# A change to a kernel

A Trainium2 kernel in Tile for eight cores. Each change is traced through the code before it is run; then its result is given, and at the end why.

## The inputs

From the reference program:

~~~python
kernel_name = 'mk_adj_resnorm_d4_adj_128_351ec7'
~~~

The reference program's inputs, by name, type and shape, before any split over the cores:

~~~text
x: bfloat16 [4096, 128]
adj: bfloat16 [4096, 4096]
L0_gnn_W: bfloat16 [128, 128]
L0_gnn_a: bfloat16 [256, 1]
L1_gnn_W0: bfloat16 [3, 128, 256]
L1_gnn_b0: bfloat16 [256]
L1_gnn_W1: bfloat16 [3, 256, 128]
L1_gnn_b1: bfloat16 [128]
L2_gnn_weight: bfloat16 [128, 128]
L2_gnn_att_src: bfloat16 [1, 4, 32]
L2_gnn_att_dst: bfloat16 [1, 4, 32]
L2_gnn_bias: bfloat16 [128]
L3_gnn_W_self: bfloat16 [128, 128]
L3_gnn_W_neigh: bfloat16 [128, 128]
~~~

## The kernel

This version passes the check below. Parts that the changes do not touch are left out, as marked.

~~~python
import concourse.bass as bass
import concourse.tile as tile
from concourse import mybir
from concourse.masks import make_identity
from contextlib import ExitStack
A = mybir.AluOpType
AF = mybir.ActivationFunctionType
AX = mybir.AxisListType
BF = mybir.dt.bfloat16
F32 = mybir.dt.float32
I32 = mybir.dt.int32
RG = [list(range(8))]
EPS = 1e-5
SAFE = 60.0
# ... lines 15 to 68 stand in the diff
    out = outs[0]
    def sync_dep(later, earlier):
        tc.add_manual_dep(later.ins if hasattr(later, "ins") else later, (earlier.ins if hasattr(earlier, "ins") else earlier).name,
                          mybir.DependencyInfo(mybir.DependencyClass.Sync, mybir.DependencyReason.DATA), reason="order")
    es = ExitStack()
    with es:
        man = es.enter_context(ExitStack())
        man.enter_context(tc.manual_schedule())
# ... lines 77 to 91 stand in the diff
        nc.scalar.dma_start(out=a2[:], in_=ins["L0_gnn_a"][:, :].rearrange("(k p) o -> p (k o)", p=128))
        pid = nc.sync.partition_id()
        base = pid * 512
        xo = eP.tile([128, 4, 128], BF, name="xo")
        nc.sync.dma_start(out=xo[:], in_=x[bass.ds(base, 512), :].rearrange("(p b) f -> p b f", b=4))
        adjT = big.tile([128, 32, 512], BF, name="adjT")
        posT = big.tile([128, 32, 512], BF, name="posT")
        adjC = big.tile([128, 32, 512], BF, name="adjC")
        A2 = posT
        adjrow_v = adj[bass.ds(base, 512), :].rearrange("(p b) j -> p b j", b=4)
        rows = [adjC[:, 4 * i:4 * i + 4, :].rearrange("p c f -> p (c f)") for i in range(8)]
        def load_row(i):
            return nc.sync.dma_start(out=rows[i], in_=adjrow_v[:, i // 2, (i % 2) * 2048:(i % 2 + 1) * 2048])
        ident = const.tile([128, 128], BF, name="ident")
        make_identity(nc, ident[:])
        nc.scalar.preload_act_table_set("natural_log_exp_and_others")
        ones_row = const.tile([1, 512], BF, name="ones_row")
        nc.vector.memset(ones_row[:], 1.0)
        zrow = const.tile([1, 128], BF, name="zrow")
        nc.vector.memset(zrow[:], 0.0)
        m32 = const.tile([128, 32], BF, name="m32")
        sel = const.tile([128, 5], F32, name="sel")
        def zero_bank(bank, n):
            nc.tensor.matmul(bank[:, 0:n], zrow[:], ones_row[:, 0:n], start=True, stop=False)
# ... lines 116 to 122 stand in the diff
        exB = const.tile([128, NE], BF, name="exB")
        ex = [t.rearrange("p (r b f) -> p r b f", r=8, b=4) for t in (exA[:, 0:NE], exB[:], exA[:, NE:2 * NE])]
        ev2 = exA.rearrange("p (r b f) -> p r b f", r=8, b=4)
        ev2f = exA32[:].rearrange("p (r b f) -> p r b f", r=8, b=4)
# ... lines 127 to 133 stand in the diff
        for i in range(3):
            load_row(i)
        sem_i = [0]
        def send(dst, src, acq, pat="R p f -> S p R f"):
            s = cc.sems[sem_i[0]]
            sem_i[0] += 1
            inc = cc.remote_dma_broadcast_einops(dst, src, remote_sem=s, repeat=pat)
            cc.wait_inc(s, inc, acquire=[acq])
        tW = tp("tW")
        nc.tensor.transpose(tW[:, 0:128], W[:], ident[:])
        WT = eP.tile([128, 128], BF, name="WT")
        nc.vector.tensor_copy(WT[:], tW[:, 0:128])
        pWa = mm("pWa")
        nc.tensor.matmul(pWa[:, 0:2], WT[:], a2[:], start=True, stop=True)
        wahl = const.tile([128, 4], BF, name="wahl")
        nc.vector.tensor_copy(wahl[:, 0:2], pWa[:, 0:2])
        nc.vector.tensor_tensor(wahl[:, 2:4], pWa[:, 0:2], wahl[:, 0:2], A.subtract)
        tX = tp("tX")
        for b in range(4):
            nc.tensor.transpose(tX[:, b * 128:(b + 1) * 128], xo[:, b, :], ident[:])
        xT = eP.tile([128, 4, 128], BF, name="xT")
        nc.vector.tensor_copy(xT[:].rearrange("p b f -> p (b f)"), tX[:, 0:512])
        pU = mm("pU")
        for b in range(4):
            nc.tensor.matmul(pU[:, b * 4:b * 4 + 4], xT[:, b, :], wahl[:], start=True, stop=True)
        u32 = const.tile([128, 4, 2], F32, name="u32")
        nc.vector.tensor_reduce(u32[:], pU[:, 0:16].rearrange("p (b k t) -> p b t k", b=4, k=2), AX.X, A.add)
# ... lines 161 to 166 left out
        lastU = nc.vector.tensor_tensor(miUv[:, :, :, 1], u32[:], miUv[:, :, :, 0], A.subtract)
        send(evU[:], miU[:], evU[:], "R p b f -> S p R b f")
        nc.vector.tensor_tensor(m32[:], ident[:, 0:32], ident[:, 32:64], A.add)
        nc.vector.tensor_tensor(m32[:], m32[:], ident[:, 64:96], A.add)
        nc.vector.tensor_tensor(m32[:], m32[:], ident[:, 96:128], A.add)
        m4 = m32[:, 0:4].rearrange("p (t k) -> p t k", k=2)
        nc.vector.tensor_tensor(sel[:, 0:2], m4[:, :, 0], m4[:, :, 1], A.add)
        nc.vector.tensor_copy(sel[:, 2:3], m32[:, 4:5])
        nc.vector.tensor_copy(sel[:, 3:5], m32[:, 0:2])
        sync_dep(load_row(3), lastU)
        for i in range(4, 8):
            load_row(i)
        ones_col = const.tile([128, 1], BF, name="ones_col")
        nc.vector.memset(ones_col[:], 1.0)
        epst = const.tile([128, 1], F32, name="epst")
        nc.vector.memset(epst[:], EPS)
        def cload(name, shape, ap, eng=nc.sync):
            t = (wL if name in ("W0", "b0r", "b1r") else const).tile(shape, BF, name=name)
# ... lines 185 to 196 left out
        Ws = cload("Ws", [128, 128], ins["L3_gnn_W_self"][:, :])
        Wn = cload("Wn", [128, 128], ins["L3_gnn_W_neigh"][:, :])
        negc = const.tile([128, 4], F32, name="negc")
        hw = eP.tile([128, 4, 128], F32, name="hw")
        ngs = {}
        def tr_half(i):
            b, hf = i // 2, i % 2
            bs = slice(b * 128, (b + 1) * 128)
            rv = rows[i].rearrange("p (r q k) -> p r k q", r=4, k=4)
            for q in range(2):
                t = tp("tA")
                c0 = hf * 16 + q * 8
                for k in range(8):
                    c = c0 + k
                    nc.tensor.transpose(t[:, k * 128:(k + 1) * 128], rv[:, c // 4 - 4 * hf, c % 4, :], ident[:])
# ... lines 212 to 215 left out
                else:
                    nc.scalar.copy(dst, src)
        def mk(i):
            b, hf = i // 2, i % 2
            bs = slice(b * 128, (b + 1) * 128)
            ng = ngp.tile([128, 16, 128], BF, name="ng", bufs=3)
            ngs[i] = ng
            cs = slice(hf * 16, hf * 16 + 16)
# ... lines 224 to 226 left out
        ngx = tc.sbuf_pool(name="ngp", bufs=1, reuse_waits="tile")
        ngp = ngx.__enter__()
        def l0a_half(i):
            b, hf = i // 2, i % 2
            bs = slice(b * 128, (b + 1) * 128)
            if hf == 0:
                accL[b] = mm(f"acc{b}")
                zero_bank(accL[b], 128)
            acc = accL[b]
            for k in range(16):
# ... lines 237 to 239 left out
                nc.tensor.matmul(o, posU[:, c, :], posT[:, c, bs], start=False, stop=False, tile_position=(0, 32 * t))
            for k in range(16):
# ... lines 242 to 244 left out
                nc.tensor.matmul(o, negU[:, c, :], ngs[i][:, k, :], start=False, stop=(c >= 28), tile_position=(0, 32 * t))
        asbs, pe3s = {}, {}
        def asb_(b):
            asbs[b] = wk.tile([128, 128], F32, name="asb", bufs=2)
            nc.vector.tensor_copy(asbs[b][:], accL[b][:, 0:128])
        def pe3_(b):
            pe3s[b] = mm(f"pe3_{b}")
            nc.tensor.matmul(pe3s[b][:, 0:3], asbs[b][:], sel[:, 0:3], start=True, stop=True)
        def ech(b):
            e3 = wk.tile([128, 3], F32, name="e3")
            nc.scalar.activation(e3[:], pe3s[b][:, 0:3], AF.Copy, scale=0.2)
            e8 = wk.tile([128, 2], F32, name="e8")
            nc.scalar.activation(e8[:], pe3s[b][:, 0:2], AF.Relu, scale=0.8)
            e2t = wk.tile([128, 2], F32, name="e2t")
            nc.gpsimd.tensor_tensor(e2t[:], e3[:, 0:2], e8[:], A.add)
            e2l = e2t[:]
            ec = wk.tile([128, 1], F32, name="ec")
            nc.gpsimd.tensor_scalar(ec[:], e2l[:, 0:1], SAFE, -SAFE, A.min, A.max)
            w1 = wk.tile([128, 1], F32, name="w1")
            nc.scalar.activation(w1[:], ec[:], AF.Exp)
            nc.scalar.activation(mi[0][:, b, 0:128], hw[:, b, :], AF.Copy, scale=w1[:, 0:1])
            nc.scalar.copy(mi[0][:, b, 128:129], w1[:])
            ehl = mi[0][:, b, 130:134].rearrange("p (t k) -> p t k", k=2)
            nc.gpsimd.tensor_copy(ehl[:, :, 0], e2l)
            nc.gpsimd.tensor_tensor(ehl[:, :, 1], e2l, ehl[:, :, 0], A.subtract)
            f2 = wk.tile([128, 2], F32, name="f2")
            nc.gpsimd.tensor_scalar(f2[:, 0:1], e2l[:, 0:1], SAFE, None, A.is_gt)
            nc.gpsimd.tensor_scalar(f2[:, 1:2], e2l[:, 0:1], -SAFE, None, A.is_lt)
            nc.gpsimd.tensor_tensor(mi[0][:, b, 129:130], f2[:, 0:1], f2[:, 1:2], A.add)
            nc.gpsimd.tensor_copy(negc[:, b:b + 1], e3[:, 2:3])
            send(ex[0][:, :, b, :], mi[0][:, b, :], ex[0][:, :, b, :])
# ... lines 276 to 284 left out
        pH = mm("pH")
        for b in range(4):
            nc.tensor.matmul(pH[:, b * 128:(b + 1) * 128], xT[:, b, :], W[:], start=True, stop=True)
        nc.scalar.copy(hw[:].rearrange("p b f -> p (b f)"), pH[:])
# ... lines 289 to 319 left out
        ngx.__exit__(None, None, None)
        def prod(acc, src, width=128, pre=False, after=None, lhs=None, tail=2, flip=True):
            after = after or {}
            def one(b, r, q, st, sp):
                c = 4 * r + q
                a_ = adjT[:, c, b * 128:(b + 1) * 128]
                if flip:
                    return nc.tensor.matmul(acc[b][:, 0:width], a_, src(r, q), start=st, stop=sp)
                return nc.tensor.matmul(acc[b][:, 0:width], src(r, q), a_, start=st, stop=sp)
            first = {}
            for q in range(4 - tail):
                for r in range(8):
                    for b in range(4):
                        m = one(b, r, q, (not pre) and q == 0 and r == 0, False)
                        if r == 0 and b == 0:
                            first[q] = m
                if ("q", q) in after:
                    after["q", q](first[q])
            for b in range(4):
                for q in range(4 - tail, 4):
                    for r in range(8):
                        one(b, r, q, False, q == 3 and r == 7)
                    if (b, q) in after:
                        after[b, q]()
        adjC_v = adj[:, bass.ds(base, 512)].rearrange("(r p b) m -> p r b m", r=8, b=4)
        def load_C(rs_, gate):
            for r in rs_:
                d = nc.sync.dma_start(out=adjC[:, r * 4:(r + 1) * 4, :], in_=adjC_v[:, r, :, :])
                sync_dep(d, gate)
        def square(rs_):
            for r in rs_:
                nc.vector.tensor_tensor(A2[:, r * 4:(r + 1) * 4, :], adjC[:, r * 4:(r + 1) * 4, :], adjC[:, r * 4:(r + 1) * 4, :], A.mult)
        def ln_block(y, dst, mv, rs, b):
            ln_stats(y, mv, b)
            return ln_norm(y, dst, mv, rs, b)
        def ln_stats(y, mv, b):
            st = wk.tile([128, 6], F32, name="st")
            nc.vector.bn_stats(st[:], y)
            nc.vector.bn_aggr(mv[:, b, :], st[:])
        def ln_norm(y, dst, mv, rs, b, eng=None):
            lnv = wk.tile([128, 1], F32, name="lnv")
            nc.scalar.activation(lnv[:], mv[:, b, 1:2], AF.Ln, bias=epst[:, 0:1])
            nc.scalar.activation(rs[:, b:b + 1], lnv[:], AF.Exp, scale=-0.5)
            return (eng or nc.vector).tensor_scalar(dst, y, mv[:, b, 0:1], rs[:, b:b + 1], A.subtract, A.mult)
        def ln_tiles(nm):
            return (const.tile([128, 4, 2], F32, name="mv" + nm), const.tile([128, 4], F32, name="rs" + nm))
        def own_T(src, d, name):
            t = tp("t" + name)
            for b in range(4):
                nc.tensor.transpose(t[:, b * 128:(b + 1) * 128], src(b), ident[:])
            nc.vector.tensor_copy(d[:], t[:, 0:512])
        accs = [mm(f"n0_{b}") for b in range(4)]
        pden = mm("pden")
        rd = const.tile([128, 4], F32, name="rd")
        flg = const.tile([1, 1], I32, name="flg")
        badb = const.tile([128, 1], BF, name="badb")
        y0 = eP.tile([128, 4, 128], F32, name="y0")
        pden2 = mm("pden2")
        pdv = pden2[:, 0:8].rearrange("p (b k) -> p b k", k=2)
        dsb = eP.tile([128, 512], F32, name="dsb")
        def den_mm(q):
            if q == 0:
                zero_bank(pden, 512)
            for r in range(8):
                t = r % 4
                nc.tensor.matmul(pden[32 * t:32 * t + 2, :], ex[0][:, r, q, 128:130], posT[:, 4 * r + q, :],
                                 start=False, stop=(q == 3 and r >= 4), tile_position=(0, 32 * t))
# ... lines 387 to 391 left out
        def derived():
            global_["Wd0"] = Wd0 = wL.tile([128, 256], BF, name="Wd0")
            nc.vector.tensor_tensor(Wd0[:], W0[:, 0, :], W0[:, 2, :], A.subtract)
            global_["W02"] = W02 = wL.tile([128, 256], BF, name="W02")
            nc.vector.tensor_scalar(W02[:], W0[:, 2, :], 2.0, None, A.mult)
            global_["V"] = V = wL.tile([128, 2, 3, 128], BF, name="V")
            nc.vector.tensor_scalar(V[:, :, 0, :], W1[:, :, 2, :], 2.0, None, A.mult)
            nc.vector.tensor_copy(V[:, :, 1, :], W1[:, :, 1, :])
            nc.vector.tensor_tensor(V[:, :, 2, :], W1[:, :, 0, :], W1[:, :, 2, :], A.subtract)
            hm = const.tile([128, 4], BF, name="hm")
            nc.vector.tensor_reduce(hm[:], ident[:].rearrange("p (h k) -> p h k", h=4), AX.X, A.max)
            asd = const.tile([128, 8], BF, name="asd")
            af = const.tile([128, 2], F32, name="af")
            nc.vector.tensor_copy(af[:, 0:1], ats[:])
            nc.vector.tensor_copy(af[:, 1:2], atd[:])
            nc.vector.tensor_scalar(asd[:, 0:4], hm[:], af[:, 0:1], None, A.mult)
            nc.vector.tensor_scalar(asd[:, 4:8], hm[:], af[:, 1:2], None, A.mult)
            pv = mm("pv")
            nc.tensor.matmul(pv[:, 0:8], L2w[:], asd[:], start=True, stop=True)
            tw = tp("tw")
            nc.tensor.transpose(tw[:, 0:128], L2w[:], ident[:])
            global_["HW2"] = HW2 = const.tile([128, 140], BF, name="HW2")
            nc.vector.tensor_copy(HW2[:, 0:128], tw[:, 0:128])
            for k, m_ in enumerate((-0.8, 1.0, 0.2)):
# ... lines 416 to 421 stand in the diff
            nc.scalar.copy(bib[:], pb[:, 0:128])
        global_ = {}
        def exact_attention():
            with tc.sbuf_pool(name="fb", bufs=1) as fb:
                scr = posT[:].rearrange("p c f -> p (c f)").bitcast(F32).rearrange("p (t c m) -> p t c m", t=2, c=8)
                S, T1 = scr[:, 0], scr[:, 1]
                P = fb.tile([128, 8, 512], BF, name="P")
                xf = fb.tile([128, 8, 4, 128], BF, name="xf")
                nc.sync.dma_start(out=xf[:], in_=x[:, :].rearrange("(r p b) f -> p r b f", r=8, b=4))
                ee = fb.tile([128, 2, 32], F32, name="ee")
                exv = exA[:, 0:NE].rearrange("p (c f) -> p c f", f=PW0)
                for t in range(2):
                    nc.vector.tensor_tensor(ee[:, t, :], exv[:, :, 130 + 2 * t], exv[:, :, 131 + 2 * t], A.add)
                i32 = fb.tile([128, 128], F32, name="i32")
                nc.vector.tensor_copy(i32[:], ident[:])
# ... lines 437 to 444 left out
                pA, pB, pC = mm("fpA"), mm("fpB"), mm("fpC")
                def scores(k):
                    At = adjT[:, 8 * k:8 * k + 8, :]
                    eb = [ee[:, t, 8 * k:8 * k + 8].unsqueeze(2).to_broadcast([128, 8, 512]) for t in range(2)]
                    nc.vector.scalar_tensor_tensor(S, At, 0.0, eb[0], A.is_gt, A.mult)
                    nc.vector.scalar_tensor_tensor(T1, At, 0.0, eb[1], A.is_lt, A.mult)
                    nc.vector.tensor_tensor(S, S, T1, A.add)
                    nc.vector.tensor_scalar(T1, At, 0.0, -9e15, A.is_equal, A.mult)
                    nc.vector.tensor_tensor(S, S, T1, A.add)
                for k in range(4):
                    scores(k)
                    dst = mx if k == 0 else dg
                    nc.vector.tensor_reduce(dst[:], S.rearrange("p c m -> p m c"), AX.X, A.max)
# ... lines 458 to 461 left out
                nc.vector.tensor_reduce(m4[:], pA[:].rearrange("p (b j) -> p b j", b=4), AX.X, A.max)
                for b in range(4):
                    nc.vector.tensor_scalar(dg[:, b * 128:(b + 1) * 128], i32[:], m4[:, b:b + 1], None, A.mult)
                nc.tensor.matmul(pA[:], o32[:], dg[:], start=True, stop=True)
                nc.vector.tensor_copy(mx[:], pA[:])
                for k in range(4):
                    scores(k)
                    nc.vector.tensor_tensor(S, S, mx[:].unsqueeze(1).to_broadcast([128, 8, 512]), A.subtract)
                    nc.scalar.activation(P[:], S, AF.Exp)
                    for c in range(8):
                        nc.tensor.matmul(pB[:], obf[:], P[:, c, :], start=(k == 0 and c == 0), stop=(k == 3 and c == 7))
                    nc.vector.tensor_tensor(P[:], P[:], adjT[:, 8 * k:8 * k + 8, :], A.mult)
                    for c in range(8):
                        nc.tensor.matmul(pC[:], xf[:, 2 * k + c // 4, c % 4, :], P[:, c, :], start=(k == 0 and c == 0), stop=(k == 3 and c == 7))
                nc.vector.reciprocal(mx[:], pB[:])
                nc.vector.tensor_tensor(zT[:], pC[:], mx[:], A.mult)
                for b in range(4):
                    nc.tensor.matmul(pA[:, b * 128:(b + 1) * 128], zT[:, b * 128:(b + 1) * 128], W[:], start=True, stop=True)
                nc.vector.tensor_tensor(yx[:].rearrange("p b f -> p (b f)"), yx[:].rearrange("p b f -> p (b f)"), pA[:], A.add)
                nc.vector.memset(rd[:], 0.0)
        def guard():
            bad = wk.tile([128, 4], F32, name="bad")
            nc.vector.tensor_tensor(bad[:], pdv[:, :, 1], negc[:], A.add)
            bad1 = wk.tile([128, 1], F32, name="bad1")
            nc.vector.tensor_reduce(bad1[:], bad[:], AX.X, A.add)
            nc.vector.tensor_copy(badb[:], bad1[:])
            nc.vector.tensor_scalar(rd[:], pdv[:, :, 0], 1e-37, None, A.max)
            nc.vector.reciprocal(rd[:], rd[:])
        def guard2():
            pf = pden2[:, 8:9]
            nc.tensor.matmul(pf[0:1, 0:1], ones_col[:], badb[:], start=True, stop=True)
            nc.vector.tensor_scalar(flg[:], pf[0:1, 0:1], 0.0, None, A.is_gt)
        def take_guard():
            rv = nc.values_load(flg[0:1, 0:1], min_val=0, max_val=1)
            with tc.If(rv > 0):
                exact_attention()
        def dens(first):
            load_C((0, 1, 2, 3), first)
            derived()
            for q in range(4):
# ... lines 502 to 517 stand in the diff
        l1x = tc.sbuf_pool(name="l1", bufs=1, reuse_waits="tile")
        l1 = l1x.__enter__()
        x1T = l1.tile([128, 512], BF, name="x1T")
        Y1T = l1.tile([128, 512], BF, name="Y1T")
        Y2T = l1.tile([128, 512], BF, name="Y2T")
        hT = l1.tile([128, 2, 512], BF, name="hT")
        accs = [mm(f"n1_{b}") for b in range(4)]
# ... lines 525 to 537 stand in the diff
        def q1_2(first):
            load_C((6, 7), first)
            own_T(lambda b: Y1[:, b, 0:128], Y1T, "Y1T")
            for b in range(4):
                phb[b] = mm(f"ph{b}")
                bs = slice(b * 128, (b + 1) * 128)
                for h in range(2):
                    hs = slice(h * 128, (h + 1) * 128)
                    o = phb[b][:, hs]
                    nc.tensor.matmul(o, b0r[:, hs], ones_row[:, 0:128], start=(h == 0), stop=False)
                    nc.tensor.matmul(o, Wd0[:, hs], x1T[:, bs], start=False, stop=False)
                    nc.tensor.matmul(o, W0[:, 1, hs], Y1T[:, bs], start=False, stop=False)
        def fin2a(b):
            bs = slice(b * 128, (b + 1) * 128)
            nc.vector.tensor_copy(Y2T[:, bs], accs2[b][:, 0:128])
        Es = {}
        def fin2b(b):
            bs = slice(b * 128, (b + 1) * 128)
            pv_ = phb[b][:, 0:256].rearrange("p (h m) -> p h m", h=2)
            for h in range(2):
                nc.tensor.matmul(pv_[:, h, :], W02[:, h * 128:(h + 1) * 128], Y2T[:, bs], start=False, stop=(h == 1))
            E = wk.tile([128, 2, 128], F32, name="E")
            nc.scalar.activation(E[:], pv_, AF.Relu, scale=-1.0)
            nc.scalar.activation(E[:], E[:], AF.Exp, scale=-1.0)
            Es[b] = (E, pv_)
        def fin2h(b):
            E, pv_ = Es[b]
            nc.vector.scalar_tensor_tensor(hT[:, :, b * 128:(b + 1) * 128], E[:], -1.0, pv_, A.add, A.max)
        accs3 = [None] * 4
        def fin2c(b):
            bs = slice(b * 128, (b + 1) * 128)
            pt = mm(f"pt{b}")
            for h in range(2):
                nc.tensor.matmul(pt[:, 0:128], hT[:, h, bs], V[:, h, 0, :], start=(h == 0), stop=(h == 1))
            mark[b] = nc.vector.tensor_copy(T2[:, b, 0:128], pt[:, 0:128])
            send(ex[0][:, :, b, 0:128], T2[:, b, 0:128], ex[0][:, :, b, 0:128])
        def pre(k):
            def f(b):
                accs3[b] = mm(f"n{k}_{b}")
                if k == 4:
                    nc.tensor.matmul(accs3[b][:, 0:128], ones_row[:, 0:128], b1r[:], start=True, stop=False)
                for h in range(2):
                    nc.tensor.matmul(accs3[b][:, 0:128], hT[:, h, b * 128:(b + 1) * 128], V[:, h, k - 2, :], start=(h == 0 and k == 3), stop=False)
            return f
        square((3, 4, 5))
        prod(accs2, lambda r, q: ex[2][:, r, q, 0:128], flip=False, after={("q", 1): q1_2,
# ... lines 584 to 595 left out
        square((6, 7))
        accs = list(accs3)
        Q = mi[1]
        def fin3(b, accs=accs):
            mark[b] = nc.vector.tensor_copy(Q[:, b, 0:128], accs[b][:, 0:128])
            send(ex[1][:, :, b, 0:128], Q[:, b, 0:128], ex[1][:, :, b, 0:128])
        prod(accs, lambda r, q: ex[0][:, r, q, 0:128], pre=True, after={
             (0, 3): lambda: fin3(0), (1, 3): lambda: fin3(1), (2, 3): lambda: fin3(2), (3, 3): lambda: fin3(3)})
        pre4 = pre(4)
        for b in range(4):
            pre4(b)
        accs = list(accs3)
        mv1, rs1 = ln_tiles("1")
# ... lines 609 to 614 stand in the diff
            E4 = wk.tile([128, 128], F32, name="E4")
            nc.scalar.activation(E4[:], accs[b][:, 0:128], AF.Relu, scale=-1.0)
            nc.scalar.activation(E4[:], E4[:], AF.Exp, scale=-1.0)
            y = wk.tile([128, 128], F32, name="y")
            nc.vector.scalar_tensor_tensor(y[:], E4[:], -1.0, accs[b][:, 0:128], A.add, A.max)
            y2 = wk.tile([128, 128], F32, name="y2", bufs=4)
            nc.vector.tensor_tensor(y2[:], y[:], x1k[:, b, :], A.add)
            ln_stats(y2[:], mv1, b)
            ys[b] = y2
        def fin4n(b):
            ln_norm(ys[b][:], x2[:, b, :], mv1, rs1, b)
        def fin4b(b):
            t = tp("tx2")
            nc.tensor.transpose(t[:, 0:128], x2[:, b, :], ident[:])
            nc.scalar.copy(x2T[:, b, :], t[:, 0:128])
        def fin4c(b):
            ph = mm("phs")
            nc.tensor.matmul(ph[:, 0:140], x2T[:, b, :], HW2[:], start=True, stop=True)
            pd = mm("pd")
            for h in range(4):
                nc.tensor.matmul(pd[:, h * 128:(h + 1) * 128], vdb[:, h, :], x2T[:, b, :], start=True, stop=True)
# ... lines 636 to 648 stand in the diff
        pds = {}
        def fin4d(b):
            nc.scalar.activation(Dv[:, b], pds[b][:].rearrange("p (h m) -> p h m", h=4), AF.Exp, scale=0.8)
        prod(accs, lambda r, q: ex[1][:, r, q, 0:128], pre=True, after={
             (0, 3): lambda: fin4a(0), (1, 3): lambda: (fin4a(1), fin4n(0)), (2, 3): lambda: (fin4a(2), fin4n(1)),
             (3, 3): lambda: (fin4a(3), fin4b(0), fin4n(2))})
        fin4c(0)
        fin4b(1)
        fin4n(3)
        fin4c(1)
        fin4d(0)
        fin4b(2)
        fin4c(2)
        fin4d(1)
# ... lines 663 to 804 stand in the diff
~~~

## The check

Each version is built for the chip and then run in the instruction-level simulator with its race detector on. The run must end, and the outputs must be finite and agree with the reference within bounds. A version can fail by a data race, a semaphore race, a deadlock, NaN or inf, wrong values, a read of memory that it has not written, or a refusal by the build. The simulator fills memory that was never written with NaN and refuses most reads of bytes that still belong to an earlier tile. Tile gives a tile its slot at its first write; tiles of one tag take their slots in the order in which the code first writes them, while other ready work may be reordered; a deadlock over slots is found when the kernel is built.

## Change 1, to the kernel above

~~~diff
--- before.py
+++ after.py
@@ -15,54 +15,56 @@
 ET = mybir.EngineType
 def input_shard_spec():
     return {}
+NA = 20
 def l2_plan():
-    order = []
-    for k in range(16):
-        order += [(k // 8 * 2, k % 8), (k // 8 * 2 + 1, k % 8)]
-    TG, TA, TT, TP = 1.3, 2.83, 1.135, 4.0
-    dve = act = pool = 0.0
-    act_q = [c for c in order if c[0] % 2 == 1]
-    dve_q = [c for c in order if c[0] % 2 == 0]
-    act_q, extra = act_q[:-1], act_q[-1:]
-    dve_q += extra
+    act_q = [(q, r) for q in (1, 2, 3) for r in range(8)][:NA]
+    dve_q = [(0, r) for r in range(8)] + [(q, r) for q in (1, 2, 3) for r in range(8)][NA:]
+    TG, TA, TT, TP = 1.3, 0.92, 1.14, 4.05
+    end = 41.0
     ev = []
     ready = []
-    act_t = 0.0
-    for c in act_q:
-        act_t += TA
-        ready.append((act_t, c))
-        ev.append((act_t - TA, "GA", c))
-        ev.append((act_t, "den", c, "a"))
+    t = 1.5
+    free = [0.0, 0.0]
+    for i, c in enumerate(act_q):
+        if i % 4 == 0:
+            ev.append((max(0.0, t - 2.5 * (i > 0)), "st", c, i // 4))
+            t += 0.5
+        for k in range(2):
+            ev.append((free[k] + 0.001 * k, "arg", c, k, i))
+            ev.append((t, "GA", c, k))
+            t += TA
+            free[k] = t
+        ready.append((t, c))
+        ev.append((t + 0.3, "den", c, "a"))
+    dve = pool = 0.0
     left = 32
     pend = []
     while left:
         due = [r for r in ready if r[0] <= dve]
         if pend:
             c, g = pend.pop(0)
-            if pool <= dve and left > 3:
+            if pool <= dve + 1.0 and max(pool, dve) + TP < end:
                 st = max(pool, dve)
                 pool = st + TP
                 ev.append((st, "TP", c))
-                ev.append((pool, "num", c, g))
+                ev.append((pool + 0.3, "num", c, g))
             else:
                 ev.append((dve, "TD", c))
                 dve += TT
-                ev.append((dve, "num", c, g))
+                ev.append((dve + 0.3, "num", c, g))
             left -= 1
         elif due:
-            t, c = due[0]
+            pend.append((due[0][1], "a"))
             ready.remove(due[0])
-            pend.append((c, "a"))
         elif dve_q:
             c = dve_q.pop(0)
             ev.append((dve, "GD", c))
             dve += TG
-            ev.append((dve, "den", c, "d"))
+            ev.append((dve + 0.3, "den", c, "d"))
             pend.append((c, "d"))
         else:
             dve = min(r[0] for r in ready)
-    ev = sorted(ev, key=lambda e: e[0])
-    return ev
+    return sorted(ev, key=lambda e: e[0])
 def kernel(tc, ins, outs):
     nc = tc.nc
     x, adj = ins["x"], ins["adj"]
@@ -77,15 +79,16 @@
         const = es.enter_context(tc.sbuf_pool(name="const", bufs=1))
         big = es.enter_context(tc.sbuf_pool(name="big", bufs=1))
         wk = es.enter_context(tc.sbuf_pool(name="wk", bufs=3))
-        ps = es.enter_context(tc.psum_pool(name="ps", bufs=1))
+        psx = tc.psum_pool(name="ps", bufs=1)
+        PS = [psx.__enter__()]
         wLx = tc.sbuf_pool(name="wl1", bufs=1, reuse_waits="tile")
         wL = wLx.__enter__()
         ePx = tc.sbuf_pool(name="early", bufs=1, reuse_waits="tile")
         eP = ePx.__enter__()
         def mm(name):
-            return ps.tile([128, 512], F32, name=name, tag="mm", bufs=8)
+            return PS[0].tile([128, 512], F32, name=name, tag="mm", bufs=8)
         def tp(name):
-            return ps.tile([128, 1024], BF, name=name, tag="mm", bufs=8)
+            return PS[0].tile([128, 1024], BF, name=name, tag="mm", bufs=8)
         W = const.tile([128, 128], BF, name="W")
         a2 = const.tile([128, 2], BF, name="a2")
         nc.scalar.dma_start(out=W[:], in_=ins["L0_gnn_W"][:, :])
@@ -116,7 +119,7 @@
         evU = const.tile([128, 8, 4, 4], BF, name="evU")
         miU = const.tile([128, 4, 4], BF, name="miU")
         PW0 = 134
-        PW2 = 284
+        PW2 = 292
         NE = 32 * PW0
         exA32 = const.tile([128, 16 * PW2], F32, name="exA")
         exA = exA32[:].bitcast(BF)
@@ -127,7 +130,8 @@
         mi = [const.tile([128, 4, PW0], BF, name=f"mi{i}") for i in range(3)]
         miPf = const.tile([128, 4, PW2 // 2], F32, name="miP")
         mi2 = miPf[:].bitcast(BF)
-        W2N = [144, 284, 144, 284]
+        W2N = [144, 292, 292, 292]
+        nc.vector.memset(mi2[:, :, 144:160], 0.0)
         NS = 1 + 4 * 8
         cctx = tc.collective(replica_groups=RG, shared_outs=[evU[:], exA32[:], exB[:], adjC[:, 0:8, :]], sems=NS)
         cc = cctx.__enter__()
@@ -416,6 +420,9 @@
                 nc.vector.tensor_scalar(HW2[:, 128 + 4 * k:132 + 4 * k], pv[:, 0:4], m_, None, A.mult)
             global_["vdb"] = vdb = const.tile([128, 4, 128], BF, name="vdb")
             nc.vector.tensor_copy(vdb[:], pv[:, 4:8].unsqueeze(2).to_broadcast([128, 4, 128]))
+            global_["vdx"] = vdx = const.tile([128, 4, 32], BF, name="vdx")
+            nc.vector.memset(vdx[:], 0.0)
+            nc.vector.tensor_copy(vdx[:, :, 0:2], pv[:, 4:8].unsqueeze(2).to_broadcast([128, 4, 2]))
             pb = mm("pb")
             nc.tensor.matmul(pb[:, 0:128], ones_row[:, 0:128], bir[:], start=True, stop=True)
             global_["bib"] = bib = const.tile([128, 128], F32, name="bib")
@@ -502,16 +509,18 @@
                 den_mm(q)
         mv0, rs0 = ln_tiles("0")
         x1 = mi[1]
+        nc.gpsimd.memset(x1[:, :, 128:129], 1.0)
+        rgd = const.tile([128, 4], F32, name="rgd")
         mark = {}
         def fin0(b):
             nc.vector.scalar_tensor_tensor(y0[:, b, :], accs[b][:, 0:128], rd[:, b:b + 1], yx[:, b, :], A.mult, A.add)
             ln_stats(y0[:, b, :], mv0, b)
         def fin0n(b):
             ln_norm(y0[:, b, :], x1[:, b, 0:128], mv0, rs0, b)
-            send(ex[1][:, :, b, 0:128], x1[:, b, 0:128], ex[1][:, :, b, 0:128])
+            send(ex[1][:, :, b, 0:129], x1[:, b, 0:129], ex[1][:, :, b, 0:129])
         prod(accs, lambda r, q: ex[0][:, r, q, 0:128], after={("q", 1): dens, (0, 3): lambda: (den_sum(), guard()),
              (1, 2): guard2, (1, 3): lambda: (take_guard(), fin0(0), fin0(1), fin0n(0)), (2, 3): lambda: (fin0(2), fin0n(1)), (3, 3): lambda: (fin0(3), fin0n(2), fin0n(3))})
-        Wd0, W02, V, HW2, vdb, bib = (global_[k] for k in ("Wd0", "W02", "V", "HW2", "vdb", "bib"))
+        Wd0, W02, V, HW2, vdb, vdx, bib = (global_[k] for k in ("Wd0", "W02", "V", "HW2", "vdb", "vdx", "bib"))
         x1k = const.tile([128, 4, 128], BF, name="x1k")
         nc.gpsimd.tensor_copy(x1k[:], x1[:, :, 0:128])
         ePx.__exit__(None, None, None)
@@ -525,13 +534,15 @@
         Y1 = mi[2]
         def fin1(b):
             mark[b] = nc.vector.tensor_copy(Y1[:, b, 0:128], accs[b][:, 0:128])
+            nc.vector.tensor_scalar(rgd[:, b:b + 1], accs[b][:, 128:129], 1.0, None, A.max)
             send(ex[2][:, :, b, 0:128], Y1[:, b, 0:128], ex[2][:, :, b, 0:128])
         def q1_1(first):
             load_C((4, 5), first)
             own_T(lambda b: x1[:, b, 0:128], x1T, "x1T")
         square((0, 1, 2))
-        prod(accs, lambda r, q: ex[1][:, r, q, 0:128], after={("q", 1): q1_1,
+        prod(accs, lambda r, q: ex[1][:, r, q, 0:129], width=129, after={("q", 1): q1_1,
              (0, 3): lambda: fin1(0), (1, 3): lambda: fin1(1), (2, 3): lambda: fin1(2), (3, 3): lambda: fin1(3)})
+        nc.vector.reciprocal(rgd[:], rgd[:])
         accs2 = [mm(f"n2_{b}") for b in range(4)]
         phb = [None] * 4
         T2 = mi[0]
@@ -609,6 +620,7 @@
         x2 = const.tile([128, 4, 128], BF, name="x2")
         x2T = const.tile([128, 4, 128], BF, name="x2T")
         D = const.tile([128, 4, 512], BF, name="D")
+        Mv = const.tile([128, 512], BF, name="Mv")
         Dv = D[:].rearrange("p h (m g) -> p g h m", g=4)
         ys = {}
         def fin4a(b):
@@ -636,13 +648,16 @@
             sc = miPf[:, b, 64:76]
             e12 = wk.tile([128, 12], F32, name="e12")
             nc.scalar.activation(e12[:], ph[:, 128:140], AF.Exp)
-            nc.gpsimd.tensor_copy(sc[:, 0:8], e12[:, 0:8])
             nc.vector.tensor_copy(mi2[:, b, 0:128], ph[:, 0:128])
             if W2N[b] > 144:
-                nc.gpsimd.tensor_scalar(sc[:, 8:12], e12[:, 8:12], -1.0, None, A.mult)
-                nc.gpsimd.tensor_copy(mi2[:, b, 152:156], e12[:, 8:12])
-                nc.vector.tensor_tensor(mi2[:, b, 156:284].rearrange("p (h f) -> p h f", h=4), ph[:, 0:128].rearrange("p (h f) -> p h f", h=4),
+                p16 = mi2[:, b, 144:160].rearrange("p (h k) -> p h k", k=4)
+                nc.gpsimd.tensor_copy(mi2[:, b, 160:164], e12[:, 8:12])
+                nc.gpsimd.tensor_copy(p16[:, :, 0], e12[:, 4:8])
+                nc.gpsimd.tensor_scalar(p16[:, :, 2], mi2[:, b, 160:164], -1.0, None, A.mult)
+                nc.gpsimd.tensor_tensor(p16[:, :, 1], e12[:, 4:8], p16[:, :, 0], A.subtract)
+                nc.vector.tensor_tensor(mi2[:, b, 164:292].rearrange("p (h f) -> p h f", h=4), ph[:, 0:128].rearrange("p (h f) -> p h f", h=4),
                                         e12[:, 8:12].unsqueeze(2).to_broadcast([128, 4, 32]), A.mult)
+            nc.gpsimd.tensor_copy(sc[:, 0:8], e12[:, 0:8])
             w_ = W2N[b]
             send(ev2f[:, :, b, 0:w_ // 2], miPf[:, b, 0:w_ // 2], ev2f[:, :, b, 0:w_ // 2])
             pds[b] = pd
@@ -663,142 +678,185 @@
         fin4b(3)
         fin4c(3)
         fin4d(2)
+        pdx = mm("pdx")
+        nc.tensor.matmul(pdx[:], vdx[:].rearrange("p h k -> p (h k)"), x2T[:].rearrange("p b f -> p (b f)"), start=True, stop=True)
         fin4d(3)
+        nc.scalar.activation(Mv[:].rearrange("p (m g) -> p g m", g=4), pdx[:].rearrange("p (g m) -> p g m", g=4), AF.Exp, scale=0.8)
         x2b = const.tile([128, 4, 128], F32, name="x2b")
         l1x.__exit__(None, None, None)
         wLx.__exit__(None, None, None)
         l2 = es.enter_context(tc.sbuf_pool(name="l2", bufs=1, reuse_waits="tile"))
-        pdn = mm("pdn")
-        pnm = mm("pnm")
-        pfx = mm("pfx")
+        psx.__exit__(None, None, None)
+        ps2x = tc.psum_pool(name="ps2", bufs=1, reuse_waits="tile")
+        ps2 = ps2x.__enter__()
+        pdn, pnm, pfx, pst = (ps2.tile([128, 512], F32, name=n) for n in ("pdn", "pnm", "pfx", "pst"))
+        pair = [ps2.tile([128, 1024], F32, name=f"pair{k}") for k in range(2)]
         ev = l2_plan()
-        pe_ev = [e for e in ev if e[1] in ("den", "num")]
-        dens_ = [e for e in pe_ev if e[1] == "den"]
-        nums = [e for e in pe_ev if e[1] == "num"]
+        dens_ = [e for e in ev if e[1] == "den"]
+        nums = [e for e in ev if e[1] == "num"]
         fixes = [e for e in dens_ if e[3] == "a"]
+        stc = [e[2] for e in ev if e[1] == "arg" and e[3] == 0]
         pn_first = [True]
         Gs, Ts = {}, {}
-        Gb = [l2.tile([128, 4, 512], BF, name=f"G{i}") for i in range(6)]
+        Gb = [l2.tile([128, 4, 512], BF, name=f"G{i}") for i in range(5)]
         Tb = [l2.tile([128, 4, 512], BF, name=f"T{i}") for i in range(5)]
+        St = l2.tile([128, NA, 128], BF, name="St")
         nc.gpsimd.tensor_tensor(x2b[:], x2[:], bib[:].unsqueeze(1).to_broadcast([128, 4, 128]), A.add)
-        if True:
-            for e in ev:
-                q, r = e[2]
-                c = 4 * r + q
-                sc = ev2f[:, r, q, 64:76]
-                if e[1] in ("GA", "GD"):
-                    G = Gb[len(Gs) % len(Gb)]
-                    Gs[c] = G[:]
+        def newG(c):
+            if c not in Gs:
+                Gs[c] = Gb[len(Gs) % len(Gb)][:]
+            return Gs[c]
+        for e in ev:
+            q, r = e[2]
+            c = 4 * r + q
+            sc = ev2f[:, r, q, 64:76]
+            if e[1] == "st":
+                i0 = 4 * e[3]
+                grp = stc[i0:i0 + 4]
+                for j, (q_, r_) in enumerate(grp):
                     for h in range(4):
-                        if e[1] == "GD":
-                            nc.vector.tensor_scalar(G[:, h, :], D[:, h, :], sc[:, h:h + 1], sc[:, 4 + h:5 + h], A.max, A.mult)
-                        else:
-                            nc.scalar.activation(G[:, h, :], D[:, h, :], AF.Relu, scale=sc[:, 4 + h:5 + h], bias=sc[:, 8 + h:9 + h])
-                elif e[1] in ("TD", "TP"):
-                    Tt = Tb[len(Ts) % len(Tb)]
-                    Ts[c] = Tt
-                    (nc.gpsimd if e[1] == "TP" else nc.vector).tensor_tensor(
-                        Tt[:], Gs[c], A2[:, c, :].unsqueeze(1).to_broadcast([128, 4, 512]), A.mult)
-                elif e[1] == "den":
-                    first, last = e is dens_[0], e is dens_[-1]
-                    adC = adjC[:, c, :].rearrange("p (m g) -> p g m", g=4)
-                    Gv = Gs[c].rearrange("p h (m g) -> p g h m", g=4)
+                        nc.tensor.matmul(pst[32 * h:32 * h + 32, j * 128:(j + 1) * 128], ev2[:, r_, q_, 144 + 4 * h:176 + 4 * h], ident[:],
+                                         start=True, stop=True, tile_position=(0, 32 * h))
+                n = len(grp)
+                nc.scalar.copy(St[:, i0:i0 + n, :], pst[:, 0:n * 128].rearrange("p (c f) -> p c f", f=128))
+            elif e[1] == "arg":
+                for h in (2 * e[3], 2 * e[3] + 1):
+                    nc.tensor.matmul(pair[e[3]][:, (h % 2) * 512:(h % 2 + 1) * 512], St[32 * h:32 * h + 4, e[4], :], Mv[32 * h:32 * h + 4, :],
+                                     start=True, stop=True, tile_position=(32 * h, 0))
+            elif e[1] == "GA":
+                G = newG(c)
+                nc.scalar.activation(G[:, 2 * e[3]:2 * e[3] + 2, :], pair[e[3]][:].rearrange("p (h m) -> p h m", h=2), AF.Relu)
+            elif e[1] == "GD":
+                G = newG(c)
+                for h in range(4):
+                    nc.vector.tensor_scalar(G[:, h, :], D[:, h, :], sc[:, h:h + 1], sc[:, 4 + h:5 + h], A.max, A.mult)
+            elif e[1] in ("TD", "TP"):
+                Tt = Tb[len(Ts) % len(Tb)]
+                Ts[c] = Tt
+                (nc.gpsimd if e[1] == "TP" else nc.vector).tensor_tensor(
+                    Tt[:], Gs[c], A2[:, c, :].unsqueeze(1).to_broadcast([128, 4, 512]), A.mult)
+            elif e[1] == "den":
+                first, last = e is dens_[0], e is dens_[-1]
+                adC = adjC[:, c, :].rearrange("p (m g) -> p g m", g=4)
+                Gv = Gs[c].rearrange("p h (m g) -> p g h m", g=4)
+                for g in range(4):
+                    for t in range(4):
+                        nc.tensor.matmul(pdn[32 * t:32 * t + 32, g * 128:(g + 1) * 128].rearrange("p (h m) -> p h m", h=4),
+                                         adC[:, g, 32 * t:32 * t + 32], Gv[:, g, :, 32 * t:32 * t + 32],
+                                         start=(first and g == 0), stop=(last and g == 3), tile_position=(0, 32 * t))
+                if e[3] == "a":
+                    A2v = A2[:, c, :].rearrange("p (m g) -> p g m", g=4)
                     for g in range(4):
-                        for t in range(4):
-                            nc.tensor.matmul(pdn[32 * t:32 * t + 32, g * 128:(g + 1) * 128].rearrange("p (h m) -> p h m", h=4),
-                                             adC[:, g, 32 * t:32 * t + 32], Gv[:, g, :, 32 * t:32 * t + 32],
-                                             start=(first and g == 0), stop=(last and g == 3), tile_position=(0, 32 * t))
-                    if e[3] == "a":
-                        A2v = A2[:, c, :].rearrange("p (m g) -> p g m", g=4)
-                        for g in range(4):
-                            nc.tensor.matmul(pnm[:, g * 128:(g + 1) * 128], A2v[:, g, :], ev2[:, r, q, 156:284], start=pn_first[0], stop=False)
-                            pn_first[0] = False
-                            nc.tensor.matmul(pfx[:, g * 4:g * 4 + 4], adC[:, g, :], ev2[:, r, q, 152:156],
-                                             start=(e is fixes[0] and g == 0), stop=(e is fixes[-1] and g == 3))
-                else:
-                    last = e is nums[-1]
-                    Tv = Ts[c][:].rearrange("p h (m g) -> p g h m", g=4)
-                    for g in range(4):
-                        for h in range(4):
-                            nc.tensor.matmul(pnm[:, g * 128 + h * 32:g * 128 + h * 32 + 32], Tv[:, g, h, :], ev2[:, r, q, h * 32:h * 32 + 32],
-                                             start=pn_first[0], stop=(last and g == 3 and h == 3))
-                            pn_first[0] = False
+                        nc.tensor.matmul(pnm[:, g * 128:(g + 1) * 128], A2v[:, g, :], ev2[:, r, q, 164:292], start=pn_first[0], stop=False)
+                        pn_first[0] = False
+                        nc.tensor.matmul(pfx[:, g * 4:g * 4 + 4], adC[:, g, :], ev2[:, r, q, 160:164],
+                                         start=(e is fixes[0] and g == 0), stop=(e is fixes[-1] and g == 3))
+            else:
+                last = e is nums[-1]
+                Tv = Ts[c][:].rearrange("p h (m g) -> p g h m", g=4)
+                for g in range(4):
+                    for h in range(4):
+                        nc.tensor.matmul(pnm[:, g * 128 + h * 32:g * 128 + h * 32 + 32], Tv[:, g, h, :], ev2[:, r, q, h * 32:h * 32 + 32],
+                                         start=pn_first[0], stop=(last and g == 3 and h == 3))
+                        pn_first[0] = False
         mv2, rs2 = ln_tiles("2")
         x3 = const.tile([128, 4, 128], BF, name="x3")
         sx = const.tile([128, 4, 128], F32, name="sx")
         Z = mi[2]
-        nc.gpsimd.memset(Z[:, :, 128:129], 1.0)
-        zs = {}
         dm = wk.tile([128, 16, 32], F32, name="dm", bufs=1)
         den = wk.tile([128, 16], F32, name="den", bufs=1)
-        def z_den(k):
-            ks, kd = slice(8 * k, 8 * k + 8), slice(256 * k, 256 * k + 256)
-            nc.vector.tensor_tensor(dm[:, ks, :], pdn[:, kd].rearrange("p (k m) -> p k m", m=32), m32[:].unsqueeze(1).to_broadcast([128, 8, 32]), A.mult)
-            nc.vector.tensor_reduce(den[:, ks], dm[:, ks, :], AX.X, A.add)
-            nc.vector.tensor_tensor(den[:, ks], den[:, ks], pfx[:, ks], A.add)
-            nc.vector.reciprocal(den[:, ks], den[:, ks])
-        def z_a(g):
-            z = wk.tile([128, 128], F32, name="z", bufs=4)
-            nc.vector.tensor_tensor(z[:].rearrange("p (h f) -> p h f", h=4), pnm[:, g * 128:(g + 1) * 128].rearrange("p (h f) -> p h f", h=4),
-                                    den[:, g * 4:g * 4 + 4].unsqueeze(2).to_broadcast([128, 4, 32]), A.mult)
-            nc.vector.tensor_tensor(z[:], z[:], x2b[:, g, :], A.add)
-            ln_stats(z[:], mv2, g)
-            zs[g] = z
+        zz = wk.tile([128, 16, 32], F32, name="zz", bufs=1)
+        zv = zz[:].rearrange("p (g h) f -> p g (h f)", g=4)
+        H = [slice(0, 8), slice(8, 16)]
+        def z_dm(k):
+            nc.vector.tensor_tensor(dm[:, H[k], :], pdn[:, 256 * k:256 * k + 256].rearrange("p (k m) -> p k m", m=32), m32[:].unsqueeze(1).to_broadcast([128, 8, 32]), A.mult)
+        def z_mul(k):
+            nc.vector.tensor_tensor(zz[:, H[k], :], pnm[:, 256 * k:256 * k + 256].rearrange("p (k f) -> p k f", f=32),
+                                    den[:, H[k]].unsqueeze(2).to_broadcast([128, 8, 32]), A.mult)
+        def z_add(k):
+            nc.vector.tensor_tensor(zv[:, 2 * k:2 * k + 2, :], zv[:, 2 * k:2 * k + 2, :], x2b[:, 2 * k:2 * k + 2, :], A.add)
+        sts = {}
+        def z_bn(g):
+            sts[g] = wk.tile([128, 6], F32, name="zst", bufs=4)
+            nc.vector.bn_stats(sts[g][:], zv[:, g, :])
+        def z_ag(g):
+            nc.vector.bn_aggr(mv2[:, g, :], sts[g][:])
+        def z_rs(k):
+            sl = slice(2 * k, 2 * k + 2)
+            lnv = wk.tile([128, 2], F32, name="lnv2")
+            nc.scalar.activation(lnv[:], mv2[:, sl, 1], AF.Ln, bias=epst[:, 0:1])
+            nc.scalar.activation(rs2[:, sl], lnv[:], AF.Exp, scale=-0.5)
         def z_n(g):
-            ln_norm(zs[g][:], x3[:, g, :], mv2, rs2, g)
+            nc.vector.tensor_scalar(x3[:, g, :], zv[:, g, :], mv2[:, g, 0:1], rs2[:, g:g + 1], A.subtract, A.mult)
         def z_b(g):
-            t = tp("tx3")
+            pr = pair[g % 2]
+            t = pr[:, 0:512].bitcast(BF)
             nc.tensor.transpose(t[:, 0:128], x3[:, g, :], ident[:])
             x3T = wk.tile([128, 128], BF, name="x3T")
             nc.scalar.copy(x3T[:], t[:, 0:128])
-            pz = mm("pz")
-            nc.tensor.matmul(pz[:, 0:128], x3T[:], Wn[:], start=True, stop=True)
-            nc.tensor.matmul(pz[:, 128:256], x3T[:], Ws[:], start=True, stop=True)
-            zs[g] = pz
+            nc.tensor.matmul(pr[:, 512:640], x3T[:], Wn[:], start=True, stop=True)
+            nc.tensor.matmul(pr[:, 640:768], x3T[:], Ws[:], start=True, stop=True)
         def z_c(g):
-            nc.scalar.copy(Z[:, g, 0:128], zs[g][:, 0:128])
-            send(ex[1][:, :, g, 0:129], Z[:, g, 0:129], ex[1][:, :, g, 0:129])
+            nc.scalar.copy(Z[:, g, 0:128], pair[g % 2][:, 512:640])
+            send(ex[1][:, :, g, 0:128], Z[:, g, 0:128], ex[1][:, :, g, 0:128])
         def z_d(g):
-            nc.vector.tensor_tensor(sx[:, g, :], zs[g][:, 128:256], x3[:, g, :], A.add)
-        z_den(0)
-        z_a(0)
-        z_den(1)
+            nc.vector.tensor_tensor(sx[:, g, :], pair[g % 2][:, 640:768], x3[:, g, :], A.add)
+        z_dm(0)
+        z_dm(1)
+        nc.vector.tensor_reduce(den[:, H[0]], dm[:, H[0], :], AX.X, A.add)
+        nc.vector.tensor_reduce(den[:, H[1]], dm[:, H[1], :], AX.X, A.add)
+        nc.vector.tensor_tensor(den[:], den[:], pfx[:, 0:16], A.add)
+        nc.vector.reciprocal(den[:], den[:])
+        z_mul(0)
+        z_mul(1)
+        z_add(0)
+        z_add(1)
+        z_bn(0)
+        z_bn(1)
+        z_ag(0)
+        z_ag(1)
+        z_rs(0)
+        z_bn(2)
+        z_bn(3)
+        z_ag(2)
+        z_ag(3)
         z_n(0)
         z_b(0)
-        z_a(1)
+        z_n(1)
+        z_rs(1)
         z_c(0)
-        z_a(2)
-        z_n(1)
         z_b(1)
-        z_a(3)
+        z_d(0)
         z_n(2)
         z_c(1)
         z_b(2)
+        z_d(1)
         z_n(3)
         z_c(2)
         z_b(3)
         z_c(3)
-        for g in range(4):
-            z_d(g)
+        z_d(2)
+        z_d(3)
+        ps2x.__exit__(None, None, None)
+        PS[0] = es.enter_context(tc.psum_pool(name="ps3", bufs=1, reuse_waits="tile"))
         accs = [mm(f"n5_{b}") for b in range(4)]
         mv3, rs3 = ln_tiles("3")
         O = mi[0]
         ov = out[:, :].rearrange("(r p b) f -> p r b f", r=8, b=4)
         exo = adjC[:, 0:8, :].rearrange("p c f -> p (c f)").rearrange("p (r b f) -> p r b f", r=8, b=4)
         def fin5(b):
-            rg = wk.tile([128, 1], F32, name="rg")
-            nc.vector.tensor_scalar(rg[:], accs[b][:, 128:129], 1.0, None, A.max)
-            nc.vector.reciprocal(rg[:], rg[:])
             y = wk.tile([128, 128], F32, name="y2", bufs=4)
-            nc.vector.scalar_tensor_tensor(y[:], accs[b][:, 0:128], rg[:, 0:1], sx[:, b, :], A.mult, A.add)
+            nc.vector.scalar_tensor_tensor(y[:], accs[b][:, 0:128], rgd[:, b:b + 1], sx[:, b, :], A.mult, A.add)
             ln_stats(y[:], mv3, b)
             ys[b] = y
         def fin5n(b):
-            ln_norm(ys[b][:], O[:, b, 0:128], mv3, rs3, b)
+            last = ln_norm(ys[b][:], O[:, b, 0:128], mv3, rs3, b)
             send(exo[:, :, b, :], O[:, b, 0:128], exo[:, :, b, :])
-            if b % 2 == 1:
-                nc.sync.dma_start(out=ov[:, :, b - 1:b + 1, :], in_=exo[:, :, b - 1:b + 1, :])
-        prod(accs, lambda r, q: ex[1][:, r, q, 0:129], width=129, after={
+            if b == 3:
+                for k in (1, 3):
+                    d = nc.sync.dma_start(out=ov[:, :, k - 1:k + 1, :], in_=exo[:, :, k - 1:k + 1, :])
+                    sync_dep(d, last)
+        prod(accs, lambda r, q: ex[1][:, r, q, 0:128], after={
              (0, 3): lambda: fin5(0), (1, 3): lambda: (fin5(1), fin5n(0)), (2, 3): lambda: (fin5(2), fin5n(1)),
              (3, 3): lambda: (fin5(3), fin5n(2), fin5n(3))})
         cctx.__exit__(None, None, None)
~~~

### Trace

1. The hunks, in order.
 - `l2_plan`: new event list with "st", "arg", and two "GA" per chunk; `NA = 20`.
 - PSUM pools: `ps` becomes `PS[0]`, closed before layer 2. `ps2` holds four one-bank and two two-bank tiles; `ps3` follows.
 - `PW2` 284 to 292, `W2N` to `[144, 292, 292, 292]`, and a memset of `mi2[:, :, 144:160]`.
 - `vdx` [128,4,32], `pdx` in tag "mm", `Mv` [128,512].
 - `x1[:, :, 128:129]` is set to 1.0 and sent; the layer-1 `prod` has width 129; `rgd` keeps the degree.
 - `fin4c`: packs `p16`, columns 160:164 and 164:292.
 - Layer-2 loop: "st" fills `pst` and `St`, "arg" fills `pair[k]`, "GA" reads `pair[k]`; `Gb` has 5 buffers.
 - Tail: the z steps are split up, `z_b` uses `pair`, and both output DMAs are issued at b == 3.

2. Sends against semaphores. NS = 1 + 4*8 = 33. The sends are 1 (`evU`), then four each for ex[0] in layer 0, x1, Y1, T2, Q, ev2, Z and the output: 1 + 32 = 33. The count matches.

3. Does the packed payload fit? `miPf` has 146 floats per block, so `mi2` has 292 columns. `sc[:, 0:8]` covers bf16 columns 128 to 143, `p16` 144 to 159, then 160 to 163, then 164 to 291. `p16[:, :, 3]` is never written in `fin4c`, but the early memset makes it 0. The widest "st" operand is `144 + 4*3 : 176 + 4*3` = 156:188, below 292. Block q = 0 sends only 144 columns, and `act_q` draws from q in (1, 2, 3), so its unsent columns are not read.

4. The arithmetic of "arg". The row 32h+k of `pst` is column 144 + 4h + k: the high part, the low part, minus the threshold, 0. `vdx` has its first two columns per head set and 30 zeros, so `Mv` rows 32h and 32h+1 are exp(0.8 d) and rows 32h+2 and 32h+3 are exp(0) = 1. The product is (hi + lo)*M - c, and `AF.Relu` then gives what the removed scale/bias form gave. As mathematics it holds.

5. PSUM rules. `ps2` takes 4*2 KiB + 2*4 KiB = 16 KiB, exactly eight banks. The "arg" matmuls of h = 0..3 use row tiles 0, 32, 64, 96 and go to four different banks, one per head, so no two row tiles share a bank. The Trainium skill's PSUM page says that different row tiles may not write one bank at the same time; here they do not. The "st" matmuls share the bank of `pst` across four column tiles, each on its own quadrant, and each has start=True with nothing to accumulate.

6. The slot of `pdx`. Counting "mm" first writes from `n4_0` as 0: tx2, phs, pd of block 0 are 4, 5, 6; of block 1 are 7, 8, 9; of block 2 are 10, 11, 12; of block 3 are 13, 14, 15. So `pdx` is 16, and of numbers 0 to 15 only 15, pd of block 3, has a reader later in the code. No cycle arises.

7. The degree column. `prod(..., width=129)` multiplies adjT with a column of ones in `ex[1]`, which `send(ex[1][:, :, b, 0:129], ...)` delivers. `rgd` is max(deg, 1), inverted once after the loop. Q and Z later send only 0:128. `fin5` uses `rgd[:, b:b + 1]`, the same row sums as the removed code took in the last layer.

8. The plan, first trip. `t = 1.5`, `free = [0.0, 0.0]`. At i = 0, `i % 4 == 0`, and the event is `(max(0.0, t - 2.5 * (i > 0)), "st", c, 0)`. Since `i > 0` is False, its time is 1.5. Then t = 2.0. The inner loop appends `(free[k] + 0.001 * k, "arg", c, k, i)`: 0.0 for k = 0 and 0.001 for k = 1. "GA" is at 2.0 and 2.92.

9. Does the sort restore st before arg? `sorted(ev, key=lambda e: e[0])` orders by time only. It gives arg (0.0), GD (0,0) at 0.0, arg (0.001), TP at 1.3, GD (0,1) at 1.3, then st at 1.5. The order of appending helps only between equal times, and 0.0 is not 1.5. The two "arg" events of chunk 0 therefore stand before the first "st".

10. What does the first event execute? The loop `for e in ev` traces in that order. The "arg" branch issues a matmul with `St[32 * h:32 * h + 4, e[4], :]`, e[4] = 0, h = 0 and 1. The only writer of `St` is `nc.scalar.copy(St[:, i0:i0 + n, :], ...)` in the "st" branch, and `St = l2.tile(...)` has no memset. So the first matmul of the loop reads `St[:, 0, :]` before any instruction writes it. `St` does not even hold a slot then, since a slot comes with the first write.

11. Can reordering put the copy first? Dependencies follow the traced order: a read before the write is an order the copy must respect, not one it must feed. Nothing orders the copy ahead. The bytes of l2 are either fresh (NaN) or left by closed pools such as `l1`, `wl1` and `early`.

12. A middle trip. At i = 4, t = 2.0 + 8*0.92 = 9.36; st is at 6.86. free[0] = 8.44 and free[1] = 9.36, so arg falls at 8.44 and 9.361, after st. In the last group, i = 16, st is again 2.5 before t and arg about 0.92 before it. The fault lies in chunk 0 alone.

13. The order of arg against GA elsewhere. At i = 1, free[0] = 2.92 and free[1] = 3.84; GA at 3.84 and 4.76. arg (2.92) comes at the end of the GA that began at 2.0, so each overwrite of `pair` is traced after its reader.

14. `Gb` reuse over the first trips: first uses are GD 0.0, GD 1.3, GA 2.0, GD 3.74, GA 3.84. The sixth use falls after 5 and takes the buffer of chunk (0,0), whose TP and den were traced at 1.3 and 1.6. No overwrite ahead of a reader appears there; the full plan was not run out.

15. Tail. Both final DMAs are traced after all four output sends and carry `sync_dep(d, last)`. `n5_b` waits on banks of `ps2` whose readers are traced earlier; no wait points forward.

16. Weighing. The read of `St[:, 0, :]` ahead of its only writer is certain on every schedule and comes as the first layer-2 event. It should be reported as a read of memory never written or still another tile's; NaN in the results would be a later consequence of the same read. The forecast is a failure of kind G.

Verdict before the run: it reads memory that it has not written, or goes out of bounds (chance of passing: 4 in 100).

### Result

The version read memory that it had not written, or went out of bounds.

~~~text
concourse.bass_interp.WorkerFailure: Worker process crashed during simulation: 1 (exit code 1), 2 (exit code 1), 3 (exit code 1), 4 (exit code 1), 5 (exit code 1), 6 (exit code 1), 7 (exit code 1), 8 (exit code 1)
Worker 1 raised RuntimeError: Attempt to read data for sbuf tensor St_2096 (id: 170) accessed memory that's uninitialized
(The other workers' errors are in this exception's `raised`, and on stderr.)
~~~

## Trying a fix

Steps 9 and 10 found this fault: the unwritten tensor `St_2096` in worker 1's message is the tile `St`, read by chunk 0's "arg" matmuls at 0.0 and 0.001, while its first filling copy waits for the "st" event at 1.5.

~~~diff
--- before.py
+++ after.py
@@ -28,5 +28,5 @@
     for i, c in enumerate(act_q):
         if i % 4 == 0:
-            ev.append((max(0.0, t - 2.5 * (i > 0)), "st", c, i // 4))
+            ev.append((max(0.0, t - 2.5), "st", c, i // 4))
             t += 0.5
         for k in range(2):
~~~

The first "st" time becomes max(0.0, -1.0) = 0.0, and the stable sort keeps it ahead of "arg" at 0.0, which is appended later. Later groups keep their times. The full plan, recounted, reuses no `Gb` or `Tb` buffer ahead of a traced reader. The risks left lie past the first error: placement of the new PSUM pools, the `pair` banks, semaphore order in the tail and bf16 rounding in the thresholds. Chance of passing: 77 in 100.

The patched version passed the check.

The pass confirms that an "st" stamp of 0.0, appended ahead of the "arg" at 0.0, fills `St` before its first read. It does not prove the separate hunks, and the patched version was not run on a chip. The patch cures the fault. Only the special case for i = 0 goes, and no part of the change is lost. Raising chunk 0's two "arg" stamps above 1.5, yet keeping each below the stamp of the "GA" that reads its `pair` (2.0 and 2.92), would have been another place to mend.

## Why change 1 failed

Tile derives dependencies from the order in which the code issues the accesses, so a copy issued after a read must follow that read and cannot feed it. Before the change there was no `St`: the removed `AF.Relu` form took its scale and bias from `sc` and its input from `D`, all written before the loop. A chip would be harmed (not run): by the code, chunk 0 would take its weights from stale bytes. The rule agrees with the message, and the order comes from the code.

The trace in hindsight. The forecast was right, and for the true cause: step 9 decided it by the sort, and step 10 tied it to the only writer of `St`. One false step is 12: "In the last group, i = 16, st is again 2.5 before t and arg about 0.92 before it". The second "arg" there has `free[1]` equal to t itself, so it is 0.001 after t; only the first is 0.92 before. The order after "st" still holds. Step 11's answer, that nothing puts the copy ahead of the read, agrees with the result. Step 14 left the later trips of `Gb` unrun; the patched version keeps those lines, and its pass covers them in the simulator only.

To carry over. When a kernel's issue order comes from a list sorted by modelled times, compute the first entries by hand and check that each producer's stamp comes before its consumer's, or equals it with the producer appended first, since append order helps only between equal stamps.
